# A change to a kernel

A Trainium2 kernel in raw Bass. Each change is traced through the code before it is run; then its result is given, and at the end why.

## The inputs

The reference program's inputs, by name, type and shape:

~~~text
L0_attn_a_x: float32 [4, 512, 128]
L0_attn_a_W: float32 [400, 128]
L0_attn_b_Wi: float32 [128, 128]
L0_attn_b_Wf: float32 [128, 128]
L0_attn_b_Wg: float32 [128, 128]
L0_attn_b_conv_i: float32 [128, 4]
L0_attn_b_conv_f: float32 [128, 4]
L0_attn_b_g_norm_weight: float32 [128]
L0_attn_b_Wo: float32 [128, 128]
L0_ffn_gate_w: float32 [8, 128]
L0_ffn_expert_bias: float32 [8]
L0_ffn_w1: float32 [8, 128, 352]
L0_ffn_w2: float32 [8, 352, 128]
L0_ffn_w3: float32 [8, 128, 352]
~~~

## The kernel

This version passes the check below. Parts that the changes do not touch are left out, as marked.

~~~python
from contextlib import ExitStack
import concourse.bass as bass
from concourse import mybir
F32 = mybir.dt.float32
BF16 = mybir.dt.bfloat16
I32 = mybir.dt.int32
U32 = mybir.dt.uint32
ALU = mybir.AluOpType
ACT = mybir.ActivationFunctionType
AX = mybir.AxisListType
ADD, SUB, MUL = ALU.add, ALU.subtract, ALU.mult
P = 128
B, T, C = 4, 512, 128
NT = B * T // P
TB = T // P
H, HS = 16, 8
VW = HS + 1
GH = 4
NG = H // GH
GROUPS = B * NG
NE, HID = 8, 352
HC = [(0, 128), (128, 128), (256, 96)]
HP = P * len(HC)
TOPK = 2
HT = NT // 2
JOBS = 24
LN_EPS = 1e-5
LOG_EPS = 1e-7
CONV_K = 4
# ... lines 30 to 33 left out
UNITS = 10
# ... lines 35 to 39 left out
PLAN = unit_plan()
# ... lines 41 to 47 left out
def build(nc, x, W, Wi, Wf, Wg, conv_i, conv_f, gnw, Wo, gate_w, ebias, w1, w2, w3, out):
# ... lines 49 to 54 left out
    with ExitStack() as ctx:
        def sb(name, shape, dt=F32):
            return ctx.enter_context(nc.sbuf_tensor(name, shape, dt))
        def sem(name):
            return ctx.enter_context(nc.semaphore(name))
        ps = ctx.enter_context(nc.psum_tensor("ps", [P, 8, 512], F32))
# ... lines 61 to 63 left out
        ones = sb("ones", [P, P])
        trib = sb("trib", [P, P], BF16)
        onesb = sb("onesb", [P, P], BF16)
# ... lines 67 to 72 left out
        mhalf = sb("mhalf", [P, HT])
        ebt = sb("ebt", [P, NE])
        WT = sb("WT", [P, 3 * C + H])
        gwT = sb("gwT", [P, NE])
        xt = sb("xt", [P, NT, C])
        xh = sb("xh", [P, NT, C])
        xT = sb("xT", [P, NT * P])
# ... lines 80 to 91 left out
        s_dve = sem("s_dve")
# ... lines 93 to 98 left out
        s_xT = sem("s_xT")
        s_out = sem("s_out")
        count = {"dve": 0, "act": 0, "pool": 0}
        def link(ins, sems={"dve": s_dve, "act": s_act, "pool": s_pool}, engs={"dve": nc.vector, "act": nc.scalar, "pool": nc.gpsimd}, who="dve"):
            count[who] += 1
            ins.then_inc(sems[who], 1)
            engs[who].wait_ge(sems[who], count[who])
        def bc(ap, shape):
            return ap.to_broadcast(shape)
        def norm_stats(n, hf):
            v = nc.vector
            t = range(HT * hf, HT * hf + HT)
            for i in t:
                ins = v.bn_stats(st6[:, i, :], xt[:, i, :])
            link(ins)
            for i in t:
                ins = v.bn_aggr(mv[:, i, :], st6[:, i, :])
            ins.then_inc(s_var, 1)
        def norm_root(n, hf):
            g = nc.gpsimd
            t = slice(HT * hf, HT * hf + HT)
            g.wait_ge(s_var, 2 * n + hf + 1)
            link(g.tensor_scalar(lnv[:, t], mv[:, t, 1], LN_EPS, None, ADD), who="pool")
            g.tensor_tensor(lnr[:, t], lnv[:, t], mhalf[:, :], ALU.pow).then_inc(s_std, 1)
        def norm_apply(n, hf):
            v = nc.vector
            if n:
                v.wait_ge(s_xTp, 4 * n - 2 + 2 * hf)
            v.wait_ge(s_std, 2 * n + hf + 1)
            for i in range(HT * hf, HT * hf + HT):
                v.tensor_scalar(xh[:, i, :], xt[:, i, :], mv[:, i, 0:1], lnr[:, i:i + 1], SUB, MUL).then_inc(s_norm, 1)
        def turn_tensor(n, c, bank):
            pe = nc.tensor
            pe.wait_ge(s_norm, NT * n + 4 * c + 4)
            for k in range(4):
                i = 4 * c + k
                ins = pe.transpose(ps[:, bank, P * k:P * k + P], xh[:, i, :], ident[:, :])
            ins.then_inc(s_xTp, 1)
        def turn_scalar(n, c, bank):
            a = nc.scalar
            a.wait_ge(s_xTp, 4 * n + c + 1)
            a.activation(xT[:, 512 * c:512 * c + 512], ps[:, bank, :], ACT.Copy).then_inc(s_xT, 1)
# ... lines 141 to 153 left out
        first = sb("first", [P, NE])
# ... lines 155 to 157 left out
        slots = sb("slots", [P, 2, TOPK, HT], U32)
        jobf = sb("jobf", [P, JOBS])
        job_expert = sb("job_expert", [P, 2, JOBS], I32)
# ... lines 161 to 194 left out
        OT = asb("OT", [P, 7, P])
# ... lines 196 to 233 left out
        s_Y = sem("s_Y")
        s_xa = sem("s_xa")
        BK_S, BK_D, BK_OFF, BK_DIA, BK_T = 0, 3, 5, 6, 7
# ... lines 237 to 334 left out
        def proj_tensor(b):
# ... lines 336 to 349 left out
            for t in range(TB):
                i = TB * b + t
                ins = pe.matmul(ps[:, 4 + t // 2, 256 * (t % 2):256 * (t % 2) + C + H], xT[:, P * i:P * i + P],
                                WT[:, 2 * C:3 * C + H], start=True, stop=True)
            ins.then_inc(s_vzp, 1)
        def gates_tensor(hf):
# ... lines 356 to 360 left out
            for o, m in ((0, tri), (HT * H, ones)):
                ins = pe.matmul(ps[:, 6, o:o + HT * H], m[:, :], lg[:, HT * hf:HT * hf + HT, :].rearrange("p t h -> p (t h)"),
# ... lines 363 to 365 left out
            for b in range(2 * hf, 2 * hf + 2):
# ... lines 367 to 370 left out
                for i in range(TB):
                    ins = pe.transpose(ps[0:H, 7, P * i:P * i + P], Gt[:, b, i, :], ident[:, :])
# ... lines 373 to 498 left out
        LAG = 4
        LAST = UNITS * (GROUPS + 2) + LAG + 4
        def at(U, offset, stage, width=1):
# ... lines 502 to 504 left out
        def scores_tensor(G, u):
# ... lines 506 to 520 left out
            if kind == "diag":
                for j in range(TB):
                    ins = block(P * j, P, r, j, P * j)
            elif kind == "far":
                block(0, 384, r, 0, P)
                ins = block(384, P, r, 2, 3 * P)
            else:
                block(0, 256, r, 1, 2 * P)
                ins = block(256, 256, r + 1, 1, 2 * P)
            ins.then_inc(s_S, 1)
# ... lines 531 to 541 left out
        def sums_tensor(G, n):
# ... lines 543 to 545 left out
            if n == 0:
                pe.wait_ge(s_vp, len(PAIR) * (b + 1))
                pe.wait_ge(s_Q, UNITS * (G + 1))
                if G:
                    pe.wait_ge(s_Oo, G)
            if n == NOFF:
                pe.wait_ge(s_PD, GH * (G + 1))
# ... lines 553 to 555 left out
            for r in range(GH):
                u, col = block_at(r, i, j)
                ins = pe.matmul(ps[32 * r:32 * r + VW, bank, P * i:P * i + P], vp[:, b % 2, n, GH * g + r, :],
                                PP[:, G % 2, u, col:col + P], start=(n in (0, NOFF)), stop=False, skip_group_check=True)
            ins.then_inc(s_pv, 1)
        def turn_sums_tensor(G, part2):
            pe = nc.tensor
            if part2:
                pe.wait_ge(s_Y, 2 * G + 1)
                pe.wait_ge(s_Od, G + 1)
            else:
                pe.wait_ge(s_Oo, G + 1)
                if G:
                    pe.wait_ge(s_Y, 2 * G)
            for k in range(4) if part2 else range(3):
                ins = pe.transpose(ps[:, BK_T, P * k:P * k + P], OT[:, (3 if part2 else 0) + k, :], ident[:, :])
            ins.then_inc(s_OT, 1)
        def heads_tensor():
            pe = nc.tensor
            pe.wait_ge(s_gT, B)
            pe.wait_ge(s_vz, 2 * B)
# ... lines 577 to 579 left out
            for U in range(LAST):
                if U < UNITS * GROUPS:
                    scores_tensor(*divmod(U, UNITS))
# ... lines 583 to 589 stand in the diff
            for k in (BK_OFF, BK_DIA):
                v.memset(ps[:, k, :], 0.0).then_inc(s_zb, 1)
            for U in range(LAST):
                if U < UNITS * GROUPS:
# ... lines 594 to 598 left out
                at(U, 2 * UNITS + LAG - 4, lambda G, n: take_sums_vector(G, False))
                at(U, 2 * UNITS + LAG, lambda G, n: take_sums_vector(G, True))
                at(U, 2 * UNITS + LAG - 1, lambda G, n: combine_vector(G, False))
                at(U, 2 * UNITS + LAG + 3, lambda G, n: combine_vector(G, True))
# ... lines 603 to 609 stand in the diff
            v.wait_ge(s_OT, 2 * G + 1 + part2)
            turned = ps[:, BK_T, :].rearrange("p (k r c) -> p k r c", r=GH, c=32)[:, :, :, 0:VW]
            hs = slice(GH * g, GH * g + GH)
            if not part2:
                v.tensor_tensor(tmp[:], turned[:, 0:3], bc(rowf[:, b, 1:TB, hs].unsqueeze(3), [P, 3, GH, VW]), MUL).then_inc(s_Y, 1)
                return
            v.wait_ge(s_Y, 2 * G + 1)
            link(v.tensor_copy(YS[:, 0, hs, :], turned[:, 0]))
            v.tensor_tensor(YS[:, 1:TB, hs, :], turned[:, 1:4], tmp[:], ADD).then_inc(s_Y, 1)
            v.wait_ge(s_Y, 2 * G + 2)
            if g == NG - 1:
# ... lines 621 to 623 left out
                v.tensor_tensor(xb, xb, YS[:, :, :, 0:HS], ADD).then_inc(s_xa, 1)
                v.wait_ge(s_xa, b + 1)
        def square_scalar(G, u):
# ... lines 627 to 630 left out
            if G >= 2 and u == 0:
                a.wait_ge(s_pv, UNITS * (G - 1))
            a.activation(PP[:, G % 2, u, :], A[:, U % 4, :], ACT.Square, bias=feps[:, b:b + 1]).then_inc(s_Q, 1)
# ... lines 634 to 640 left out
        def take_sums_vector(G, diagonal):
            v = nc.vector
            v.wait_ge(s_pv, UNITS * G + (UNITS if diagonal else NOFF))
# ... lines 644 to 649 left out
        def heads_scalar():
            a = nc.scalar
            a.wait_ge(s_fs, 2)
            for G in range(GROUPS):
                for u in range(UNITS):
# ... lines 655 to 661 stand in the diff
                for r in range(GH):
                    u = PLAN.index(("diag", r))
                    hh = GH * G + r
                    g.wait_ge(s_E, hh + 1)
# ... lines 666 to 672 stand in the diff
        rows = sb("rows", [P, 4, C])
        rowsT = sb("rowsT", [P, 2, P])
        silu = sb("silu", [P, 2, HP])
        hid = sb("hid", [P, 2, HP])
        ysb = sb("ysb", [P, 4, C])
# ... lines 678 to 680 left out
        s_rd = sem("s_rd")
        s_re = sem("s_re")
        s_M = sem("s_M")
        s_rank = sem("s_rank")
        s_slot = sem("s_slot")
        s_job = sem("s_job")
        s_rk = sem("s_rk")
        s_scat = [sem("s_scat0"), sem("s_scat1")]
        s_row = [sem(f"s_row{k}") for k in range(4)]
        s_rTp = sem("s_rTp")
        s_rT = sem("s_rT")
        s_AB = sem("s_AB")
# ... lines 693 to 696 left out
        s_yp = sem("s_yp")
        s_y = sem("s_y")
        s_yst = [sem(f"s_yst{k}") for k in range(4)]
        s_gat = [sem(f"s_gat{k}") for k in range(B)]
        s_xm = sem("s_xm")
        PJ = JOBS // 4
        def weights_sync():
            sp = nc.sync
            sp.wait_ge(s_part, PARTS * B)
            sp.wait_ge(s_gpart, GPARTS * B)
            sp.dma_start(w13[:, :, 0, 0:HID], w1.rearrange("e c h -> c e h")).then_inc(s_ww, 16)
            sp.dma_start(w13[:, :, 1, 0:HID], w3.rearrange("e c h -> c e h")).then_inc(s_ww, 16)
# ... lines 709 to 757 stand in the diff
            def e8(ap):
# ... lines 759 to 784 stand in the diff
                link(v.tensor_tensor(Q8[:], Q8[:], iom(), MUL))
                link(v.tensor_reduce(m2[:, :], Q8[:], AX.X, ALU.min))
                link(v.tensor_tensor(oh[:, k], iom(), e8(m2[:, :]), ALU.is_equal))
                if k == 0:
                    link(v.scalar_tensor_tensor(V8[:], oh[:, 0], NEG, V8[:], MUL, ADD))
                else:
# ... lines 791 to 800 stand in the diff
                link(v.tensor_tensor_scan(cumE[:].rearrange("p e t -> p (e t)"), carry1[:].rearrange("p e t -> p (e t)"),
                                          totE[:].rearrange("p e t -> p (e t)"), 0.0, MUL, ADD))
                link(v.tensor_tensor(cmp16[:], bc(cumE[:, :, HT - 1:HT], [P, NE, HT]), bc(io128[:, :].unsqueeze(1), [P, NE, HT]), ALU.is_gt))
                link(v.tensor_reduce(tiles[:, :], cmp16[:], AX.X, ADD))
                link(v.tensor_tensor_scan(ends[:, :], ones[:, 0:NE], tiles[:, :], 0.0, MUL, ADD))
                link(v.tensor_tensor(first[:, :], ends[:, :], tiles[:, :], SUB))
                link(v.tensor_scalar(first[:, :], first[:, :], float(P), None, MUL))
# ... lines 808 to 814 stand in the diff
                if m >= 2:
                    v.wait_ge(s_xm, m - 1)
                link(v.tensor_copy(slots[:, hf], slotf[:]))
                link(v.tensor_tensor(cmpj[:], bc(iojob[:, :].unsqueeze(2), [P, JOBS, NE]), bc(ends[:, :].unsqueeze(1), [P, JOBS, NE]), ALU.is_ge))
# ... lines 819 to 825 stand in the diff
            g = nc.gpsimd
# ... lines 827 to 841 stand in the diff
                g.wait_ge(s_slot, TOPK * (m + 1))
                g.wait_ge(s_job, m + 1)
                g.wait_ge(s_zero, 32)
            g.indirect_dma_start(xr[hf], bass.IndirectOffsetOnAxis(ap=slots[:, hf, k, i:i + 1], axis=0),
                                 xs[k][:, HT * hf + i, :], None).then_inc(s_scat[hf], 16)
        def gather_pool(m):
            g, hf = nc.gpsimd, m % 2
            for k in range(4):
                g.wait_ge(s_yst[k], 16 * PJ * (m + 1))
            for i in range(HT):
                for k in range(TOPK):
                    g.indirect_dma_start(xs[k][:, HT * hf + i, :], None, yr[hf],
                                         bass.IndirectOffsetOnAxis(ap=slots[:, hf, k, i:i + 1], axis=0)).then_inc(s_gat[2 * hf + i // TB], 16)
        def add_vector(m):
            v, hf = nc.vector, m % 2
            for b in range(2 * hf, 2 * hf + 2):
                t = slice(TB * b, TB * b + TB)
                v.wait_ge(s_gat[b], 16 * TOPK * TB * (m // 2 + 1))
                link(v.tensor_tensor(xh[:, t, :], xs[0][:, t, :], xh[:, t, :], ADD))
                ins = v.tensor_tensor(xt[:, t, :], xt[:, t, :], xh[:, t, :], ADD)
            ins.then_inc(s_xm, 1)
            v.wait_ge(s_xm, m + 1)
        def looped(eng, step, lo, hi, last):
            for s in range(4 * lo):
                step(s // 4, s % 4, s)
            with eng.Fori(lo, hi) as q:
                for k in range(4):
                    step(q, k, None)
            for s in range(4 * hi, last + 1):
                step(s // 4, s % 4, s)
        def before(q, k, d):
            return (q - (d - k + 3) // 4, (k - d) % 4)
        def after(q, k):
            return (q, k + 1) if k < 3 else (q + 1, 0)
        def jobs_sync(m):
            sp = nc.sync
            hf = m % 2
            sp.wait_ge(s_scat[hf], 16 * TOPK * HT * (m // 2 + 1))
            def load(q, k):
                sp.wait_ge(s_rTp, JOBS * m + 4 * q + k - 3)
                sp.dma_start(rows[:, k, :], xr[hf][bass.ds((4 * q + k) * P, P), :]).then_inc(s_row[k], 16)
            def store(q, k):
                sp.wait_ge(s_y, JOBS * m + 4 * q + k + 1)
                sp.dma_start(yr[hf][bass.ds((4 * q + k) * P, P), :], ysb[:, k, :]).then_inc(s_yst[k], 16)
            def step(q, k, s):
                if s is None or s < JOBS:
                    if s is None or m or s >= 4:
                        load(q, k)
                    else:
                        sp.dma_start(rows[:, k, :], xr[hf][P * k:P * k + P, :]).then_inc(s_row[k], 16)
                if s is None or s >= 5:
                    store(*before(q, k, 5))
            looped(sp, step, 2, PJ, JOBS + 4)
        def jobs_tensor(m):
            pe = nc.tensor
            hf = m % 2
            pe.wait_ge(s_job, m + 1)
            if m == 0:
                pe.wait_ge(s_ww, 16 * 5)
            def turn(q, k):
                J = JOBS * m + 4 * q + k
                pe.wait_ge(s_row[k], 16 * (PJ * m + q + 1))
                if m or not isinstance(J, int) or J >= 2:
                    pe.wait_ge(s_rT, J - 1)
                pe.transpose(ps[:, 5 + k % 2, 0:P], rows[:, k, :], ident[:, :]).then_inc(s_rTp, 1)
            def up(q, k):
                J = JOBS * m + 4 * q + k
                pe.wait_ge(s_wj, J + 1)
                pe.wait_ge(s_rT, J + 1)
                if m or not isinstance(J, int) or J >= 2:
                    pe.wait_ge(s_hid, J - 1)
                for w in range(2):
                    for c in range(len(HC)):
                        ins = pe.matmul(ps[:, 2 * (k % 2) + w, P * c:P * c + P],
                                        wj[:, k % 2, w, P * c:P * c + P], rowsT[:, k % 2, :],
                                        start=True, stop=True)
                    ins.then_inc(s_AB, 1)
            def down(q, k):
                e = pe.value_load(job_expert[0:1, hf, bass.ds(4 * q + k, 1)], min_val=0, max_val=NE - 1)
                J = JOBS * m + 4 * q + k
                pe.wait_ge(s_hid, J + 1)
                if m or not isinstance(J, int) or J >= 1:
                    pe.wait_ge(s_y, J)
                for c, (h0, hw) in enumerate(HC):
                    ins = pe.matmul(ps[:, 7, 0:P], hid[0:hw, k % 2, P * c:P * c + P], w2s[0:hw, bass.ds(e, 1), c, :].squeeze(1),
# ... lines 927 to 932 stand in the diff
                    up(q, k)
# ... lines 934 to 958 stand in the diff
                if m or not isinstance(J, int) or J >= 2:
                    v.wait_ge(s_AB, 2 * (J - 1))
                v.tensor_copy(wj[:, k % 2, :, :].rearrange("p w h -> p (w h)"),
                              w13[:, bass.ds(e, 1), :, :].rearrange("p e w h -> p (e w h)")).then_inc(s_wj, 1)
            def mix(q, k):
                J = JOBS * m + 4 * q + k
                v.wait_ge(s_silu, J + 1)
                v.wait_ge(s_AB, 2 * J + 2)
# ... lines 967 to 1010 stand in the diff
        s_gg = sem("s_gg")
        s_osq = sem("s_osq")
        s_og = sem("s_og")
        s_ho = sem("s_ho")
        s_osb = sem("s_osb")
        s_ms = sem("s_ms")
        s_rt = sem("s_rt")
# ... lines 1018 to 1143 stand in the diff
            proj_sync()
            fill_sync()
            sp.wait_ge(s_fill, 64)
# ... lines 1147 to 1151 left out
            sp.wait_ge(s_xa, B)
# ... lines 1153 to 1155 left out
            for hf in range(2):
                sp.wait_ge(s_xm, hf + 3)
                sp.dma_start(out_rows[:, HT * hf:HT * hf + HT, :], xt[:, HT * hf:HT * hf + HT, :]).then_inc(s_out, 16)
            sp.wait_ge(s_out, 32)
        @block.gpsimd
        def _(g):
# ... lines 1162 to 1173 stand in the diff
        def _(a):
            for hf in range(2):
                proj_scalar(2 * hf)
                proj_scalar(2 * hf + 1)
# ... lines 1178 to 1191 stand in the diff
            for hf in range(2):
                proj_tensor(2 * hf)
# ... lines 1194 to 1207 stand in the diff
            for hf in range(2):
                norm_stats(0, hf)
                norm_apply(0, hf)
            for hf in range(2):
# ... lines 1212 to 1217 left out
                gate_rows_vector(2 * hf)
                if hf == 0:
                    for k in range(5, 10):
# ... lines 1221 to 1234 stand in the diff
        'L0_attn_b_conv_f', 'L0_attn_b_g_norm_weight', 'L0_attn_b_Wo', 'L0_ffn_gate_w', 'L0_ffn_expert_bias',
        'L0_ffn_w1', 'L0_ffn_w2', 'L0_ffn_w3']
def kernel(**inputs):
# ... lines 1238 to 1251 left out
~~~

## The check

Each version is built for the chip and then run in the instruction-level simulator with its race detector on. The run must end, and the outputs must be finite and agree with the reference within bounds. A version can fail by a data race, a semaphore race, a deadlock, NaN or inf, wrong values, a read of memory that it has not written, or a refusal by the build. The simulator fills memory that was never written with NaN and refuses most reads of bytes that still belong to an earlier tile.

## Change 1, to the kernel above

~~~diff
--- before.py
+++ after.py
@@ -583,7 +583,7 @@
                 at(U, UNITS + LAG, lambda G, n: sums_tensor(G, n), UNITS)
                 at(U, 2 * UNITS + LAG - 2, lambda G, n: turn_sums_tensor(G, False))
                 at(U, 2 * UNITS + LAG + 2, lambda G, n: turn_sums_tensor(G, True))
-                prepare_tensor(0, U)
+                prepare_heads_tensor(U)
         def heads_vector():
             v = nc.vector
             v.wait_ge(s_vz, 2 * B)
@@ -603,7 +603,8 @@
                 b, k = divmod(U - 1, UNITS * NG)
                 if b + 1 < B and k % 2 == 0 and k < 20:
                     parts_vector(b + 1, k // 2)
-                prepare_vector(0, U)
+                for stage in stages_at(IN_HEADS, U):
+                    prepare_vector(0, stage)
         def combine_vector(G, part2):
             v = nc.vector
             b, g = divmod(G, NG)
@@ -655,7 +656,8 @@
                     if PLAN[u][0] == "diag":
                         gate_scalar(G, PLAN[u][1])
                     square_scalar(G, u)
-                    prepare_scalar(0, UNITS * G + u)
+                    for stage in stages_at(IN_HEADS, UNITS * G + u):
+                        prepare_scalar(0, stage)
         def heads_pool():
             g = nc.gpsimd
             for G in range(GROUPS):
@@ -666,7 +668,7 @@
                     g.wait_ge(s_Q, UNITS * G + u + 1)
                     w = PP[:, G % 2, u, :]
                     g.tensor_tensor(w, w, E[:, hh % 4, :], MUL).then_inc(s_PD, 1)
-                    prepare_pool(0, UNITS * G + u)
+                    prepare_heads_pool(UNITS * G + u)
                 if G % NG == 1 and G // NG + 1 < B:
                     decayed_pool(G // NG + 1)
         att.close()
@@ -709,49 +711,56 @@
             sp.wait_ge(s_store, STORES * B)
             for k, (h0, hw) in enumerate(HC):
                 sp.dma_start(w2s[0:hw, :, k, :], w2[:, h0:h0 + hw, :].rearrange("e p c -> p e c")).then_inc(s_ww, 16)
-        PREP_STATS, PREP_APPLY, PREP_TURN, PREP_LOGITS = 98, 103, 109, 129
-        PREP_SOFTMAX, PREP_EXP, PREP_TOP, PREP_RANKS, PREP_SLOTS, PREP_SCALE = 130, 131, 133, 139, 140, 144
-        def turned_free(m):
-            if m == 0:
-                return lambda U: nc.tensor.wait_ge(s_Y, 2 * ((U - 2 * UNITS - LAG - 3) // UNITS + 1))
-            return lambda U: None
-        def prepare_tensor(m, U=None):
+        IN_HEADS = {"stats": 98, "apply": 103, "turn0": 109, "turn1": 119, "logits": 129, "softmax": 130, "exp": 131,
+                    "top": 133, "first": 134, "second": 136, "ranks": 139, "slots": 140, "experts": 142, "scale": 144}
+        IN_JOBS = {"stats": 0, "apply": 1, "turn0": 3, "turn1": 4, "logits": 5, "softmax": 5, "exp": 6, "top": 7,
+                   "first": 7, "second": 8, "ranks": 9, "slots": 10, "experts": 11, "scale": 11}
+        LO = 3
+        def prep_bank(m):
+            return ps[:, BK_T if m == 0 else 4, :]
+        def prepare_tensor(m, stage, U=None):
             pe = nc.tensor
             n, hf = 1 + 2 * (m // 2), m % 2
-            for k in range(2):
-                if U in (None, PREP_TURN + 10 * k):
-                    turned_free(m)(U)
-                    if U is None and k:
-                        pe.wait_ge(s_xT, 4 * n + 2 * hf + k)
-                    turn_tensor(n, 2 * hf + k, BK_T)
-            if U in (None, PREP_LOGITS):
-                turned_free(m)(U)
-                pe.wait_ge(s_xT, 4 * n + 2 * hf + 2)
+            first_turn = 4 * n + 2 * hf
+            if m == 0 and stage in ("turn0", "turn1", "logits", "ranks"):
+                pe.wait_ge(s_Y, 2 * ((U - 2 * UNITS - LAG - 3) // UNITS + 1))
+            if stage == "turn0":
+                if m:
+                    pe.wait_ge(s_rk, m)
+                turn_tensor(n, 2 * hf, BK_T if m == 0 else 4)
+            if stage == "turn1":
+                pe.wait_ge(s_xT, first_turn + 1)
+                turn_tensor(n, 2 * hf + 1, BK_T if m == 0 else 4)
+            if stage == "logits":
+                pe.wait_ge(s_xT, first_turn + 2)
                 for i in range(HT):
                     ii = HT * hf + i
-                    ins = pe.matmul(ps[:, BK_T, NE * i:NE * i + NE], xT[:, P * ii:P * ii + P], gwT[:, :], start=True, stop=True)
+                    ins = pe.matmul(prep_bank(m)[:, NE * i:NE * i + NE], xT[:, P * ii:P * ii + P], gwT[:, :], start=True, stop=True)
                 ins.then_inc(s_lgp, 1)
-            if U in (None, PREP_RANKS):
-                turned_free(m)(U)
+            if stage == "ranks":
                 pe.wait_ge(s_M, m + 1)
                 pe.wait_ge(s_const, NCONST)
                 flat = chosen[:].rearrange("p t e -> p (t e)")
-                pe.matmul(ps[:, BK_T, 0:64], trib[:, :], flat, start=True, stop=True)
-                pe.matmul(ps[:, BK_T, 64:128], onesb[:, :], flat, start=True, stop=True).then_inc(s_rank, 1)
-            for at_, s_, c in ((PREP_TURN + 2, s_xT, 4 * n + 2 * hf + 1), (PREP_TURN + 12, s_xT, 4 * n + 2 * hf + 2),
-                               (PREP_LOGITS + 2, s_rd, m + 1), (PREP_RANKS + 2, s_rk, m + 1)):
-                if U == at_:
-                    pe.wait_ge(s_, c)
-        def prepare_scalar(m, U=None):
+                pe.matmul(prep_bank(m)[:, 0:64], trib[:, :], flat, start=True, stop=True)
+                pe.matmul(prep_bank(m)[:, 64:128], onesb[:, :], flat, start=True, stop=True).then_inc(s_rank, 1)
+        def prepare_heads_tensor(U):
+            for stage, place in IN_HEADS.items():
+                if U == place:
+                    prepare_tensor(0, stage, U)
+            for stage, sem_, c in (("turn0", s_xT, 5), ("turn1", s_xT, 6), ("logits", s_rd, 1), ("ranks", s_rk, 1)):
+                if U == IN_HEADS[stage] + 2:
+                    nc.tensor.wait_ge(sem_, c)
+        def prepare_scalar(m, stage):
             a = nc.scalar
             n, hf = 1 + 2 * (m // 2), m % 2
-            for k in range(2):
-                if U in (None, PREP_TURN + 10 * k):
-                    turn_scalar(n, 2 * hf + k, BK_T)
-            if U in (None, PREP_EXP):
+            if stage in ("turn0", "turn1"):
+                turn_scalar(n, 2 * hf + int(stage[-1]), BK_T if m == 0 else 4)
+            if stage == "exp":
                 a.wait_ge(s_rd, m + 1)
                 a.activation(L8[:], L8[:], ACT.Exp).then_inc(s_re, 1)
-        def prepare_vector(m, U=None):
+        def stages_at(places, s):
+            return [stage for stage, place in places.items() if place == s]
+        def prepare_vector(m, stage):
             v = nc.vector
             n, hf = 1 + 2 * (m // 2), m % 2
             ht = slice(HT * hf, HT * hf + HT)
@@ -759,26 +768,28 @@
                 return bc(ap.unsqueeze(2), [P, HT, NE])
             def iom():
                 return bc(iom8[:, :].unsqueeze(1), [P, HT, NE])
-            if U in (None, PREP_STATS):
+            if stage == "stats":
+                if m >= 2:
+                    v.wait_ge(s_xr, HT * (hf + 1))
                 norm_stats(n, hf)
-            if U in (None, PREP_APPLY):
+            if stage == "apply":
                 norm_apply(n, hf)
-            if U in (None, PREP_SOFTMAX):
+            if stage == "softmax":
                 v.wait_ge(s_lgp, m + 1)
                 if m == 0:
                     v.wait_ge(s_eb, 16)
                     v.wait_ge(s_const, NCONST)
-                lgt = ps[:, BK_T, 0:64].rearrange("p (t e) -> p t e", e=NE)
+                lgt = prep_bank(m)[:, 0:64].rearrange("p (t e) -> p t e", e=NE)
                 link(v.tensor_reduce(m1[:, :], lgt, AX.X, ALU.max))
                 v.tensor_tensor(L8[:], lgt, e8(m1[:, :]), SUB).then_inc(s_rd, 1)
-            if U in (None, PREP_TOP):
+            if stage == "top":
                 v.wait_ge(s_re, m + 1)
                 link(v.tensor_reduce(m1[:, :], L8[:], AX.X, ADD))
                 link(v.reciprocal(m1[:, :], m1[:, :]))
                 link(v.tensor_tensor(L8[:], L8[:], e8(m1[:, :]), MUL))
                 link(v.tensor_tensor(V8[:], L8[:], bc(ebt[:, :].unsqueeze(1), [P, HT, NE]), ADD))
             for k in range(TOPK):
-                if U not in (None, PREP_TOP + 1 + 2 * k):
+                if stage != ("first", "second")[k]:
                     continue
                 link(v.tensor_reduce(m1[:, :], V8[:], AX.X, ALU.max))
                 link(v.tensor_tensor(Q8[:], V8[:], e8(m1[:, :]), ALU.is_equal))
@@ -791,10 +802,10 @@
                     v.tensor_tensor(chosen[:], oh[:, 0], oh[:, 1], ADD).then_inc(s_M, 1)
                 link(v.tensor_tensor(Q8[:], oh[:, k], L8[:], MUL))
                 link(v.tensor_reduce(wts[:, k, :], Q8[:], AX.X, ADD))
-            if U in (None, PREP_SLOTS):
+            if stage == "slots":
                 v.wait_ge(s_rank, m + 1)
-                rank = ps[:, BK_T, 0:64].rearrange("p (t e) -> p t e", e=NE)
-                tot = ps[:, BK_T, 64:128].rearrange("p (t e) -> p e t", e=NE)
+                rank = prep_bank(m)[:, 0:64].rearrange("p (t e) -> p t e", e=NE)
+                tot = prep_bank(m)[:, 64:128].rearrange("p (t e) -> p e t", e=NE)
                 v.tensor_copy(base[:], rank)
                 v.tensor_copy(totE[:], tot).then_inc(s_rk, 1)
                 v.wait_ge(s_rk, m + 1)
@@ -808,7 +819,7 @@
                 link(v.tensor_tensor(cumE[:], cumE[:], totE[:], SUB))
                 link(v.tensor_tensor(cumE[:], cumE[:], bc(first[:, :].unsqueeze(2), [P, NE, HT]), ADD))
                 link(v.tensor_tensor(base[:], base[:], cumE[:].rearrange("p e t -> p t e"), ADD))
-            if U in (None, PREP_SLOTS + 2):
+            if stage == "experts":
                 for k in range(TOPK):
                     link(v.tensor_tensor(Q8[:], oh[:, k], base[:], MUL))
                     link(v.tensor_reduce(slotf[:, k, :], Q8[:], AX.X, ADD))
@@ -819,7 +830,7 @@
                 link(v.tensor_reduce(jobf[:, :], cmpj[:], AX.X, ADD))
                 link(v.tensor_scalar(jobf[:, :], jobf[:, :], float(NE - 1), None, ALU.min))
                 v.tensor_copy(job_expert[:, hf, :], jobf[:, :]).then_inc(s_job, 1)
-            if U in (None, PREP_SCALE):
+            if stage == "scale":
                 for k in range(TOPK):
                     v.tensor_tensor(xs[k][:, ht, :], xh[:, ht, :], bc(wts[:, k, :].unsqueeze(2), [P, HT, C]), MUL).then_inc(s_slot, 1)
         def pad_pool():
@@ -827,15 +838,16 @@
             g.wait_ge(s_part, PARTS * B)
             g.wait_ge(s_gpart, GPARTS * B)
             g.memset(w13[:, :, :, HID:HP], 0.0).then_inc(s_pad, 1)
-        def prepare_pool(m, U=None):
-            n, hf = 1 + 2 * (m // 2), m % 2
-            if U is None or UNITS * 9 + 7 == U:
-                norm_root(n, hf)
-            if U is None or U >= UNITS * 14 + 2:
-                turn = 0 if U is None else GH * (U // UNITS - 14) + [u for u in range(UNITS) if PLAN[u][0] == "diag"].index(U % UNITS) - 1
-                todo = range(TOPK * HT) if U is None else range(3 * turn, min(3 * turn + 3, TOPK * HT))
-                for r in todo:
-                    scatter_pool(m, *divmod(r, TOPK), first=(r == 0))
+        def prepare_heads_pool(U):
+            if U == UNITS * 9 + 7:
+                norm_root(1, 0)
+            if U >= UNITS * 14 + 2:
+                turn = GH * (U // UNITS - 14) + [u for u in range(UNITS) if PLAN[u][0] == "diag"].index(U % UNITS) - 1
+                for r in range(3 * turn, min(3 * turn + 3, TOPK * HT)):
+                    scatter_pool(0, *divmod(r, TOPK), first=(r == 0))
+        def scatters_pool(m):
+            for r in range(TOPK * HT):
+                scatter_pool(m, *divmod(r, TOPK), first=(r == 0))
         def scatter_pool(m, i, k, first):
             g, hf = nc.gpsimd, m % 2
             if first:
@@ -927,6 +939,8 @@
                                     start=(c == 0), stop=(c == len(HC) - 1))
                 ins.then_inc(s_yp, 1)
             def step(q, k, s):
+                for stage in stages_at(IN_JOBS, s) if hf == 0 else []:
+                    prepare_tensor(m + 1, stage)
                 if s is None or s < JOBS - 1:
                     turn(*after(q, k))
                 if s is None or s < JOBS:
@@ -934,25 +948,41 @@
                 if s is None or 1 <= s:
                     down(*before(q, k, 1))
             turn(0, 0)
-            looped(pe, step, 1, PJ - 1, JOBS)
+            looped(pe, step, 1 if hf else LO, PJ - 1, JOBS)
         def jobs_scalar(m):
-            a = nc.scalar
-            def step(q, k, s):
+            a, hf = nc.scalar, m % 2
+            def take_rows(q, k):
+                J = JOBS * m + 4 * q + k
+                a.wait_ge(s_rTp, J + 1)
+                if m or not isinstance(J, int) or J >= 2:
+                    a.wait_ge(s_AB, 2 * (J - 1))
+                a.activation(rowsT[:, k % 2, :], ps[:, 5 + k % 2, 0:P], ACT.Copy).then_inc(s_rT, 1)
+            def gate(q, k):
                 J = JOBS * m + 4 * q + k
                 a.wait_ge(s_AB, 2 * J + 1)
                 if m or not isinstance(J, int) or J >= 2:
                     a.wait_ge(s_hid, J - 1)
                 a.activation(silu[:, k % 2, :], ps[:, 2 * (k % 2), 0:HP], ACT.Silu).then_inc(s_silu, 1)
-            looped(a, step, 1, PJ, JOBS - 1)
+            def take_out(q, k):
+                J = JOBS * m + 4 * q + k
+                a.wait_ge(s_yp, J + 1)
+                if m or not isinstance(J, int) or J >= 4:
+                    a.wait_ge(s_yst[k], 16 * (PJ * m + q))
+                a.activation(ysb[:, k, :], ps[:, 7, 0:P], ACT.Copy).then_inc(s_y, 1)
+            def step(q, k, s):
+                for stage in stages_at(IN_JOBS, s) if hf == 0 else []:
+                    prepare_scalar(m + 1, stage)
+                if s is None or s < JOBS - 1:
+                    take_rows(*after(q, k))
+                if s is None or s < JOBS:
+                    gate(q, k)
+                if s is None or s >= 1:
+                    take_out(*before(q, k, 1))
+            take_rows(0, 0)
+            looped(a, step, 1 if hf else LO, PJ - 1, JOBS)
         def jobs_vector(m):
             v = nc.vector
             hf = m % 2
-            def take_rows(q, k):
-                J = JOBS * m + 4 * q + k
-                v.wait_ge(s_rTp, J + 1)
-                if m or not isinstance(J, int) or J >= 2:
-                    v.wait_ge(s_AB, 2 * (J - 1))
-                v.tensor_copy(rowsT[:, k % 2, :], ps[:, 5 + k % 2, 0:P]).then_inc(s_rT, 1)
             def take_weights(q, k):
                 e = v.value_load(job_expert[0:1, hf, bass.ds(4 * q + k, 1)], min_val=0, max_val=NE - 1)
                 J = JOBS * m + 4 * q + k
@@ -967,44 +997,35 @@
                 if m or not isinstance(J, int) or J >= 2:
                     v.wait_ge(s_yp, J - 1)
                 v.tensor_tensor(hid[:, k % 2, :], silu[:, k % 2, :], ps[:, 2 * (k % 2) + 1, 0:HP], MUL).then_inc(s_hid, 1)
-            def take_out(q, k):
-                J = JOBS * m + 4 * q + k
-                v.wait_ge(s_yp, J + 1)
-                if m or not isinstance(J, int) or J >= 4:
-                    v.wait_ge(s_yst[k], 16 * (PJ * m + q))
-                v.tensor_copy(ysb[:, k, :], ps[:, 7, 0:P]).then_inc(s_y, 1)
             def step(q, k, s):
                 if s is None or s < JOBS - 1:
-                    take_rows(*after(q, k))
                     take_weights(*after(q, k))
-                if s is None or s < JOBS:
-                    mix(q, k)
-                if s is None or s >= 1:
-                    take_out(*before(q, k, 1))
+                mix(q, k)
+                for stage in stages_at(IN_JOBS, s) if hf == 0 else []:
+                    prepare_vector(m + 1, stage)
+            v.wait_ge(s_job, m + 1)
             if m == 0:
                 v.wait_ge(s_ww, 16 * 5)
                 v.wait_ge(s_pad, 1)
-            take_rows(0, 0)
             take_weights(0, 0)
-            looped(v, step, 1, PJ - 1, JOBS)
+            looped(v, step, 1 if hf else LO, PJ - 1, JOBS - 1)
         win = sb("win", [P, 3, C])
         wout = sb("wout", [P, C])
-        cw = sb("cw", [P, 2, CONV_K])
+        cw = sb("cw", [P, 2, C, CONV_K])
+        wtap = sb("wtap", [P, 2, CONV_K, C])
         gn = sb("gn", [P, 1])
-        cv = sb("cv", [P, 2, 2, T])
         sg = sb("sg", [P, 2, 4, T])
         gi = sb("gi", [P, 2, T])
         rec = sb("rec", [P, 2, T])
         gg = sb("gg", [P, 2, T])
         osq = sb("osq", [P, 2, T])
         og = sb("og", [P, 2, T])
-        osb = sb("osb", [P, NT, C])
-        msq = sb("msq", [P, NT])
-        rms = sb("rms", [P, NT])
+        osb = sb("osb", [P, 2, T])
+        msq = sb("msq", [P, B, TB])
+        rms = sb("rms", [P, B, TB])
         s_wh = sem("s_wh")
+        s_wtap = sem("s_wtap")
         s_raw = sem("s_raw")
-        s_tap = sem("s_tap")
-        s_cv = sem("s_cv")
         s_sig = sem("s_sig")
         s_gi = sem("s_gi")
         s_rec = sem("s_rec")
@@ -1018,126 +1039,104 @@
         s_xr = sem("s_xr")
         def rec_sync():
             sp = nc.sync
-            for k, w in enumerate((Wi, Wf, Wg)):
+            for k, w in enumerate((Wf, Wi, Wg)):
                 sp.dma_start(win[:, k, :], w).then_inc(s_wh, 16)
             sp.dma_start(wout[:, :], Wo).then_inc(s_wh, 16)
-            sp.dma_start(cw[:, 0, :], conv_i).then_inc(s_wh, 16)
-            sp.dma_start(cw[:, 1, :], conv_f).then_inc(s_wh, 16)
+            for k, w in enumerate((conv_f, conv_i)):
+                sp.dma_start(cw[:, k, :, :].rearrange("p c n -> p (c n)"), w.rearrange("c n -> (c n)").partition_broadcast(P)).then_inc(s_wh, 16)
             sp.dma_start(gn[:, :], gnw.rearrange("(d a) -> d a", a=1)).then_inc(s_wh, 16)
+        def taps_pool():
+            g = nc.gpsimd
+            g.wait_ge(s_wh, 16 * 7)
+            for k in range(2):
+                for tap in range(CONV_K):
+                    g.tensor_tensor(wtap[:, k, tap, :], win[:, k, :], cw[:, k, :, tap], MUL).then_inc(s_wtap, 1)
         def raw_bank(b, k):
-            return ps[:, 6 if k == 2 else 2 + k, :]
-        def square_bank(hf):
-            return ps[:, 1 if hf else 7, :]
-        def rec_tensor():
+            return ps[:, 5 * (b % 2) + k, :]
+        REC_T = 3
+        def project_tensor(b):
             pe = nc.tensor
-            pe.wait_ge(s_wh, 16 * 7)
-            def project(b):
-                pe.wait_ge(s_xT, 8 + b + 1)
-                if b:
-                    pe.wait_ge(s_gg, b)
-                    pe.wait_ge(s_cv, 2 * b)
-                for k in range(3):
-                    pe.matmul(raw_bank(b, k), win[:, k, :], xT[:, T * b:T * b + T], start=True, stop=True).then_inc(s_raw, 1)
-            def finish(b):
-                pe.wait_ge(s_og, b + 1)
-                pe.wait_ge(s_osq, b + 1)
-                if b >= 2:
-                    pe.wait_ge(s_osb, b - 1)
-                for t in range(TB):
-                    pe.matmul(ps[:, 4 + b % 2, P * t:P * t + P], og[:, b % 2, P * t:P * t + P], wout[:, :], start=True, stop=True)
-                for t in range(TB):
-                    i = TB * b + t
-                    ins = pe.matmul(square_bank(b // 2)[:, i:i + 1], osq[:, b % 2, P * t:P * t + P], ones[:, 0:1], start=True, stop=True)
-                ins.then_inc(s_ho, 1)
-            for b in range(B):
-                if b >= 2:
-                    pe.wait_ge(s_xT, 8 + b - 1)
-                turn_tensor(2, b, b % 2)
-                project(b)
-                if b:
-                    finish(b - 1)
-            finish(B - 1)
-        def rec_scalar():
+            if b:
+                pe.wait_ge(s_xT, 8 + b)
+            turn_tensor(2, b, REC_T)
+            pe.wait_ge(s_xT, 8 + b + 1)
+            if b == 0:
+                pe.wait_ge(s_wtap, 2 * CONV_K)
+            if b >= 2:
+                pe.wait_ge(s_ms, b - 1)
+                pe.wait_ge(s_osb, b - 1)
+            for k in range(2):
+                for d in range(CONV_K):
+                    ins = pe.matmul(raw_bank(b, k)[:, d:T], wtap[:, k, CONV_K - 1 - d, :], xT[:, T * b:T * b + T - d],
+                                    start=(d == 0), stop=(d == CONV_K - 1))
+                ins.then_inc(s_raw, 1)
+            pe.matmul(raw_bank(b, 2), win[:, 2, :], xT[:, T * b:T * b + T], start=True, stop=True).then_inc(s_raw, 1)
+        def finish_tensor(b):
+            pe = nc.tensor
+            pe.wait_ge(s_og, b + 1)
+            pe.wait_ge(s_osq, b + 1)
+            for t in range(TB):
+                pe.matmul(raw_bank(b, 1)[:, P * t:P * t + P], og[:, b % 2, P * t:P * t + P], wout[:, :], start=True, stop=True)
+            for t in range(TB):
+                ins = pe.matmul(raw_bank(b, 0)[:, t:t + 1], osq[:, b % 2, P * t:P * t + P], ones[:, 0:1], start=True, stop=True)
+            ins.then_inc(s_ho, 1)
+        def sigmoids_scalar(b):
             a = nc.scalar
-            for b in range(B):
-                turn_scalar(2, b, b % 2)
-                for k in range(2):
-                    a.wait_ge(s_raw, 3 * b + k + 1)
-                    if b >= 2 and k == 0:
-                        a.wait_ge(s_gi, b - 1)
-                    a.activation(cv[:, b % 2, k, :], raw_bank(b, k), ACT.Identity,
-                                 scale=cw[:, k, CONV_K - 1:CONV_K]).then_inc(s_tap, 1)
-                a.wait_ge(s_raw, 3 * b + 3)
-                if b >= 2:
-                    a.wait_ge(s_gg, b - 1)
-                    a.wait_ge(s_rec, b - 1)
-                a.activation(sg[:, b % 2, 3, :], raw_bank(b, 2), ACT.Sigmoid).then_inc(s_sig, 1)
-                a.wait_ge(s_cv, 2 * b + 2)
-                a.activation(sg[:, b % 2, 2, :], cv[:, b % 2, 0, :], ACT.Sigmoid).then_inc(s_sig, 1)
-                a.activation(sg[:, b % 2, 1, :], cv[:, b % 2, 1, :], ACT.Sigmoid, scale=-1.0).then_inc(s_sig, 1)
-                a.activation(sg[:, b % 2, 0, :], cv[:, b % 2, 1, :], ACT.Sigmoid).then_inc(s_sig, 1)
-                a.wait_ge(s_rec, b + 1)
-                if b >= 2:
-                    a.wait_ge(s_ho, b - 1)
-                a.activation(osq[:, b % 2, :], rec[:, b % 2, :], ACT.Square).then_inc(s_osq, 1)
-                if b:
-                    take_out_scalar(b - 1)
-            take_out_scalar(B - 1)
-        def take_out_scalar(b):
-            nc.scalar.wait_ge(s_ho, b + 1)
-            nc.scalar.activation(osb[:, TB * b:TB * b + TB, :].rearrange("p t c -> p (t c)"), ps[:, 4 + b % 2, :], ACT.Copy).then_inc(s_osb, 1)
-        def rec_vector():
-            v = nc.vector
-            v.wait_ge(s_wh, 16 * 7)
-            for b in range(B):
-                if b % 2 == 0:
-                    add_vector(b // 2)
-                    norm_stats(2, b // 2)
-                    norm_apply(2, b // 2)
-                for k in range(2):
-                    v.wait_ge(s_tap, 2 * b + k + 1)
-                    for tap in range(CONV_K - 1):
-                        d = CONV_K - 1 - tap
-                        acc = cv[:, b % 2, k, d:T]
-                        ins = v.scalar_tensor_tensor(acc, raw_bank(b, k)[:, 0:T - d], cw[:, k, tap:tap + 1], acc, MUL, ADD)
-                        if tap < CONV_K - 2:
-                            link(ins)
-                    ins.then_inc(s_cv, 1)
-                v.wait_ge(s_sig, 4 * b + 1)
-                if b >= 2:
-                    v.wait_ge(s_og, b - 1)
-                v.scalar_tensor_tensor(gg[:, b % 2, :], raw_bank(b, 2), gn[:, 0:1], sg[:, b % 2, 3, :], MUL, MUL).then_inc(s_gg, 1)
-                v.wait_ge(s_sig, 4 * b + 4)
-                v.wait_ge(s_cv, 2 * b + 2)
-                link(v.tensor_tensor(gi[:, b % 2, :], cv[:, b % 2, 0, :], sg[:, b % 2, 2, :], MUL))
-                v.tensor_tensor(gi[:, b % 2, :], gi[:, b % 2, :], sg[:, b % 2, 1, :], MUL).then_inc(s_gi, 1)
-                v.wait_ge(s_gi, b + 1)
-                if b >= 2:
-                    v.wait_ge(s_osq, b - 1)
-                v.tensor_tensor_scan(rec[:, b % 2, :], sg[:, b % 2, 0, :], gi[:, b % 2, :], 0.0, MUL, ADD).then_inc(s_rec, 1)
-            for hf in range(2):
-                t = slice(HT * hf, HT * hf + HT)
-                v.wait_ge(s_ho, 2 * hf + 2)
-                v.tensor_scalar(msq[:, t], square_bank(hf)[:, t], 1.0 / C, LN_EPS, MUL, ADD).then_inc(s_ms, 1)
-                v.wait_ge(s_rt, hf + 1)
-                v.wait_ge(s_osb, 2 * hf + 2)
-                for i in range(HT * hf, HT * hf + HT):
-                    v.scalar_tensor_tensor(xt[:, i, :], osb[:, i, :], rms[:, i:i + 1], xt[:, i, :], MUL, ADD).then_inc(s_xr, 1)
-            v.wait_ge(s_xr, NT)
-        def rec_pool():
+            turn_scalar(2, b, REC_T)
+            a.wait_ge(s_raw, 3 * b + 1)
+            if b >= 2:
+                a.wait_ge(s_rec, b - 1)
+                a.wait_ge(s_gg, b - 1)
+            a.activation(sg[:, b % 2, 1, :], raw_bank(b, 0), ACT.Sigmoid, scale=-1.0).then_inc(s_sig, 1)
+            a.activation(sg[:, b % 2, 0, :], raw_bank(b, 0), ACT.Sigmoid).then_inc(s_sig, 1)
+            a.wait_ge(s_raw, 3 * b + 2)
+            a.activation(sg[:, b % 2, 2, :], raw_bank(b, 1), ACT.Sigmoid).then_inc(s_sig, 1)
+            a.wait_ge(s_raw, 3 * b + 3)
+            a.activation(sg[:, b % 2, 3, :], raw_bank(b, 2), ACT.Sigmoid).then_inc(s_sig, 1)
+        def squares_scalar(b):
+            a = nc.scalar
+            a.wait_ge(s_rec, b + 1)
+            if b >= 2:
+                a.wait_ge(s_ho, b - 1)
+            a.activation(osq[:, b % 2, :], rec[:, b % 2, :], ACT.Square).then_inc(s_osq, 1)
+        def take_output_scalar(b):
+            a = nc.scalar
+            a.wait_ge(s_ho, b + 1)
+            if b >= 2:
+                a.wait_ge(s_xr, TB * (b - 1))
+            a.activation(osb[:, b % 2, :], raw_bank(b, 1), ACT.Copy).then_inc(s_osb, 1)
+        def recur_vector(b):
+            v = nc.vector
+            v.wait_ge(s_sig, 4 * b + 3)
+            link(v.tensor_tensor(gi[:, b % 2, :], raw_bank(b, 1), sg[:, b % 2, 2, :], MUL))
+            v.tensor_tensor(gi[:, b % 2, :], gi[:, b % 2, :], sg[:, b % 2, 1, :], MUL).then_inc(s_gi, 1)
+            v.wait_ge(s_gi, b + 1)
+            if b >= 2:
+                v.wait_ge(s_osq, b - 1)
+                v.wait_ge(s_og, b - 1)
+            v.tensor_tensor_scan(rec[:, b % 2, :], sg[:, b % 2, 0, :], gi[:, b % 2, :], 0.0, MUL, ADD).then_inc(s_rec, 1)
+            v.wait_ge(s_sig, 4 * b + 4)
+            v.scalar_tensor_tensor(gg[:, b % 2, :], raw_bank(b, 2), gn[:, 0:1], sg[:, b % 2, 3, :], MUL, MUL).then_inc(s_gg, 1)
+        def output_vector(b):
+            v = nc.vector
+            v.wait_ge(s_ho, b + 1)
+            v.tensor_scalar(msq[:, b, :], raw_bank(b, 0)[:, 0:TB], 1.0 / C, LN_EPS, MUL, ADD).then_inc(s_ms, 1)
+            v.wait_ge(s_rt, b + 1)
+            v.wait_ge(s_osb, b + 1)
+            for t in range(TB):
+                i = TB * b + t
+                v.scalar_tensor_tensor(xt[:, i, :], osb[:, b % 2, P * t:P * t + P], rms[:, b, t:t + 1], xt[:, i, :], MUL, ADD).then_inc(s_xr, 1)
+        def product_pool(b):
             g = nc.gpsimd
-            for b in range(B):
-                if b % 2 == 0:
-                    norm_root(2, b // 2)
-                g.wait_ge(s_gg, b + 1)
-                g.wait_ge(s_rec, b + 1)
-                if b >= 2:
-                    g.wait_ge(s_ho, b - 1)
-                g.tensor_tensor(og[:, b % 2, :], rec[:, b % 2, :], gg[:, b % 2, :], MUL).then_inc(s_og, 1)
-            for hf in range(2):
-                t = slice(HT * hf, HT * hf + HT)
-                g.wait_ge(s_ms, hf + 1)
-                g.tensor_tensor(rms[:, t], msq[:, t], mhalf[:, :], ALU.pow).then_inc(s_rt, 1)
+            g.wait_ge(s_gg, b + 1)
+            g.wait_ge(s_rec, b + 1)
+            if b >= 2:
+                g.wait_ge(s_ho, b - 1)
+            g.tensor_tensor(og[:, b % 2, :], rec[:, b % 2, :], gg[:, b % 2, :], MUL).then_inc(s_og, 1)
+        def rms_pool(b):
+            g = nc.gpsimd
+            g.wait_ge(s_ms, b + 1)
+            g.tensor_tensor(rms[:, b, :], msq[:, b, :], mhalf[:, 0:TB], ALU.pow).then_inc(s_rt, 1)
         block = ctx.enter_context(nc.Block())
         @block.sync
         def _(sp):
@@ -1162,12 +1161,25 @@
             const_pool()
             heads_pool()
             pad_pool()
-            prepare_pool(1)
+            norm_root(1, 1)
+            taps_pool()
+            scatters_pool(1)
             gather_pool(0)
+            norm_root(2, 0)
             gather_pool(1)
-            rec_pool()
-            prepare_pool(2)
-            prepare_pool(3)
+            product_pool(0)
+            norm_root(2, 1)
+            product_pool(1)
+            rms_pool(0)
+            product_pool(2)
+            rms_pool(1)
+            norm_root(3, 0)
+            product_pool(3)
+            rms_pool(2)
+            rms_pool(3)
+            scatters_pool(2)
+            norm_root(3, 1)
+            scatters_pool(3)
             gather_pool(2)
             gather_pool(3)
         @block.scalar
@@ -1178,14 +1190,25 @@
                 gates_scalar(hf)
                 decays_scalar(hf)
             heads_scalar()
-            prepare_scalar(1)
             jobs_scalar(0)
             jobs_scalar(1)
-            rec_scalar()
-            for m in (2, 3):
-                prepare_scalar(m)
-            for m in (2, 3):
-                jobs_scalar(m)
+            sigmoids_scalar(0)
+            sigmoids_scalar(1)
+            squares_scalar(0)
+            take_output_scalar(0)
+            sigmoids_scalar(2)
+            squares_scalar(1)
+            take_output_scalar(1)
+            sigmoids_scalar(3)
+            squares_scalar(2)
+            take_output_scalar(2)
+            squares_scalar(3)
+            prepare_scalar(2, "turn0")
+            prepare_scalar(2, "turn1")
+            prepare_scalar(2, "exp")
+            take_output_scalar(3)
+            jobs_scalar(2)
+            jobs_scalar(3)
         @block.tensor
         def _(pe):
             weights_tensor()
@@ -1194,14 +1217,21 @@
                 proj_tensor(2 * hf + 1)
                 gates_tensor(hf)
             heads_tensor()
-            prepare_tensor(1)
             jobs_tensor(0)
             jobs_tensor(1)
-            rec_tensor()
-            for m in (2, 3):
-                prepare_tensor(m)
-            for m in (2, 3):
-                jobs_tensor(m)
+            project_tensor(0)
+            project_tensor(1)
+            finish_tensor(0)
+            project_tensor(2)
+            finish_tensor(1)
+            project_tensor(3)
+            finish_tensor(2)
+            for stage in ("turn0", "turn1", "logits"):
+                prepare_tensor(2, stage)
+            finish_tensor(3)
+            prepare_tensor(2, "ranks")
+            jobs_tensor(2)
+            jobs_tensor(3)
         @block.vector
         def _(v):
             v.wait_ge(s_x, 64)
@@ -1221,14 +1251,29 @@
                         parts_vector(0, k)
                 gate_rows_vector(2 * hf + 1)
             heads_vector()
-            prepare_vector(1)
             jobs_vector(0)
             jobs_vector(1)
-            rec_vector()
-            for m in (2, 3):
-                prepare_vector(m)
-            for m in (2, 3):
-                jobs_vector(m)
+            for hf in range(2):
+                add_vector(hf)
+                norm_stats(2, hf)
+                norm_apply(2, hf)
+                if hf == 0:
+                    recur_vector(0)
+                    recur_vector(1)
+            output_vector(0)
+            recur_vector(2)
+            output_vector(1)
+            recur_vector(3)
+            for stage in ("stats", "apply"):
+                prepare_vector(2, stage)
+            output_vector(2)
+            for stage in ("softmax", "top", "first", "second"):
+                prepare_vector(2, stage)
+            output_vector(3)
+            for stage in ("slots", "experts", "scale"):
+                prepare_vector(2, stage)
+            jobs_vector(2)
+            jobs_vector(3)
             add_vector(2)
             add_vector(3)
 _INS = ['L0_attn_a_x', 'L0_attn_a_W', 'L0_attn_b_Wi', 'L0_attn_b_Wf', 'L0_attn_b_Wg', 'L0_attn_b_conv_i',
~~~

### Trace

1. Diff by hunk.
- Heads: `prepare_*` calls become stage-named calls with `IN_HEADS`; the numbers 98 to 144 are kept.
- Prep functions: router work for m≥1 moves from bank 7 to bank 4. Stages for m=1 and m=3 run inside jobs 0 and 2 at `IN_JOBS` steps; new `s_xr` and `s_rk` waits.
- Jobs: `rowsT` and `ysb` evacuations move from Vector to Scalar; Vector gains `s_job`; LO=3.
- Recurrence: `cv` removed, `cw` widened, `wtap` added, `osb` halved, `msq`/`rms` reshaped; banks are 5*(b%2)+k, with 3 for turns. `s_tap`/`s_cv` go, `s_wtap` comes.
- Engine programs are reordered.

2. Space: `cv` gave back 8192 bytes per partition and `osb` 4096. `wtap` takes 4096 and `cw` grows by 4064. The total falls.

3. Heads for m=0. Old places: 109 and 119, 129, 130, 131, 133, 134 and 136, 139, 140, 142, 144; the dictionary repeats them. The trailing waits stay: `s_xT` 5 and 6, `s_rd` 1, `s_rk` 1. `stages_at` is defined after `heads_vector` but before the blocks call it, so the name resolves.

4. Loop counts. JOBS=24, PJ=6. Scalar with hf=0: s=0..11, Fori 3..4 (jobs 12..19), s=20..24. At s=24 `before(6,0,1)` is (5,3), job 23. `take_rows` covers job 0 plus 1..23. Vector runs s=0..23 with 24 mixes. All prep places are at most 11, below 4*LO=12, and `s=None` matches none. No stage is lost.

5. Can Scalar's new chain cycle? At step s it needs `s_rTp` s+2 from PE's `turn(s+1)`, first in PE's step s. `gate(s)` needs up(s), whose `s_rT` s+1 came from Scalar step s-1. `take_out(s-1)` needs down(s-1), which needs `s_hid` s from Vector step s-1 and `s_y` s-1 from Scalar step s-1. No cycle. Overwrites: bank 5/6 by `pe.wait_ge(s_rT, J - 1)`, bank 7 by `pe.wait_ge(s_y, J)`, `ysb` by `s_yst[k]`.

6. m=1 stages in jobs 0.
- Vector step 0: stats bring `s_var` to 4. The pool's `norm_root(1, 1)` follows `pad_pool`, giving `s_std` 4; Vector step 1 applies after `s_xTp` 4 and brings `s_norm` to 32.
- PE step 3: `s_rk` 1, `s_norm` 28, `s_xTp` 7; Scalar step 3 makes `s_xT` 7. PE step 4 wants 7, step 5 wants 8, which is Scalar's step 4.
- Vector softmax at step 5 follows PE's logits at step 5; Scalar exp at 6 wants `s_rd` 2; top at 7 wants `s_re` 2.
- PE ranks at step 9 wants `s_M` 2 from Vector step 8; slots at 10 wants `s_rank` 2.
Every wait points to an earlier step or to the front of the same step. Up uses banks 0-3, turns 5-6, down 7, so bank 4 is prep's alone; ranks overwrites logits only after `s_M`, which Vector raises after reading them.

7. First use of job buffers. Vector now begins with `take_weights(0, 0)` without `take_rows`. Are `job_expert` and the weights ready? `v.wait_ge(s_job, m + 1)`, `s_ww` 80 and `s_pad` stand in front. Scalar's `rowsT` write waits for `s_rTp`, itself behind a row DMA.

8. `taps_pool` waits `s_wh` 112 before `scatters_pool(1)`. If `rec_sync` followed `jobs_sync(1)`, that would be a cycle through `s_scat[1]`. The exact Sync lines are left out. The three missing lines after `sp.wait_ge(s_xa, B)` are too few for two job loops split by a call, though a conditional inside one loop is not excluded. Nothing printed shows a cycle.

9. Tap algebra. `wtap = win * cw`, with `cw` broadcast over partitions as [c,tap]. Tap 3-d multiplies x[t-d], landing in columns d:512; d=0 starts and covers all 512, so columns 1, 2 and 3 onward are accumulated after being written. This equals the old projection followed by the tap sum. Bank 0 is now f, bank 1 i: sigmoid(-f), sigmoid(f), sigmoid(i) land in slots 1, 0, 2 as the consumers expect. The last matmul stops over 3:512 only; the Trainium skill says `last_mm` has no effect in hardware. `gn` and `wout` reads follow `s_wtap`, hence `s_wh`.

10. Recurrence order. Vector add 0, stats, apply need pool gather 0 then `norm_root(2, 0)`: matched. PE projects 0 and 1 (`s_norm` 36, 40). Recur 0 and 1 complete without the pool. Pool gather 1 frees add 1; product 0 has `s_gg` 1, then `norm_root(2, 1)` gives `s_std` 6.
Output 0: `s_ho` 1 from finish 0, `s_rt` 1 after product 1. Project 2 needs `s_ms` 1 and `s_osb` 1; both precede it. Recur 2 then releases product 2, so `rms_pool(1)` follows output 1's `s_ms` 2. Finish 1 needs squares 1, after sigmoids 2, whose project 2 is earlier on PE. Project 3 needs counts of 2; recur 3 follows.
Stats m=2: `s_xr` 8 after outputs 0 and 1; pool gives `s_std` 7. Output 2 needs `s_rt` 3, after product 3 (recur 3 is done). Scalar turn0, turn1, exp meet PE's logits and Vector's softmax; finish 3 and `take_output_scalar(3)` follow, then output 3, then ranks and slots. No cycle.

11. Recurrence memory. Could Scalar and Vector read one bank together? Vector's bank 1 read waits `s_sig` 4b+3, after Scalar's read of it; bank 2 waits 4b+4. Finish writes banks 0 and 1 only after `s_og`, which implies `s_rec`, hence all their reads. `sg` reuse waits `s_rec` and `s_gg`; `rec` and `gg` wait `s_osq` and `s_og`; `osb` waits `s_xr` 4(b-1). `og` and `osq` wait `s_ho`.

12. Jobs 2 after the recurrence: turn into bank 5 waits `s_row`, behind the m=2 scatter, behind `s_slot`, behind output 3, which had read bank 5 and waited for `s_osb` 4. m=3: stats want `s_xr` 16, and pool `norm_root(3, 1)` sits between scatters 2 and 3, so `s_std` 8 arrives. `slots[:, 1]` is rewritten after `s_xm` 2.
`first_turn` is 12 and 14, equal to the twelve earlier turns, plus two.

13. Weighing. Shared counters `s_var`, `s_std`, `s_xTp`, `s_xT` advance in the same order on both sides. The riskiest new access is PE's bank 4 prep amid the jobs. Residual doubt lies in the unseen place of `rec_sync` and the shrinking accumulation ranges. The forecast is a pass.

Verdict before the run: it passes the check (chance of passing: 85 in 100).

### Result

The version passed the check.

## Why change 1 passed

A near version failed with a data race:

~~~text
RaceCondition: Single-core race (core 0)
READ(job_expert) without proper synchronization with prior op WRITE(job_expert) which is DVE instruction #792, but this READ is only synchronized with DVE instructions through #791.
Prior Instruction I-10527 : DVE TensorCopy wait:S[s_dve]>=166 out=[dt.int32@job_expert_set:[[48, 128], [1, 24]]] in=[dt.float32@jobf_set:[[24, 128], [1, 24]]]  update:S[s_job]++1
Current Instruction I-10531 : DVE TensorLoad out=[R[DVE_tmp_load_job_expert_10530]] in=[dt.int32@job_expert_set:[[48, 1], [1, 1]]] 
~~~

From that version to this one:

~~~diff
--- before.py
+++ after.py
@@ -1004,4 +1004,5 @@
                 for stage in stages_at(IN_JOBS, s) if hf == 0 else []:
                     prepare_vector(m + 1, stage)
+            v.wait_ge(s_job, m + 1)
             if m == 0:
                 v.wait_ge(s_ww, 16 * 5)
~~~

The weakest place is Vector's first read of `job_expert`. In the old order `jobs_vector` began with `take_rows(0, 0)`, whose `v.wait_ge(s_rTp, J + 1)` followed PE's transpose, itself behind `pe.wait_ge(s_job, m + 1)`. So Vector's own write was known complete before `value_load`. The change moves `take_rows` to Scalar, and that wait leaves Vector's stream. The new `v.wait_ge(s_job, m + 1)` restores the order directly.

The near version lacks exactly that line. Its message names the pair: I-10527, the TensorCopy into `job_expert` that updates `s_job`, is DVE instruction #792; I-10531, a DVE TensorLoad of `job_expert`, is synchronized only through #791. The copy ends "experts"; only the "scale" instructions, which raise `s_slot` and are not waited on by Vector, need stand between. The close ids make the entry to `jobs_vector(2)` likely; the message does not name the half. At that entry `s_ww` and `s_pad` are not waited on at all.

The rule comes from the message and agrees with the Trainium skill's Vector engine page: program order on one engine does not make a read after a write safe. Its stale reads were measured on other instructions; this register load on a chip is not run.

The trace in hindsight. The forecast was right. Step 7 decided it: it saw Vector begin with `take_weights(0, 0)` and closed `job_expert` with `v.wait_ge(s_job, m + 1)`, the very line the near version lacks. It did not name the lost `s_rTp` chain.

Step 5 is false in "first in PE's step s": in jobs 0 and 2 `prepare_tensor` stands before `turn` at steps 3, 4, 5 and 9; step 6 orders those waits, so no cycle follows. The other recounted numbers hold.

Step 8 rested on left-out Sync lines; the pass settles that no cycle arose there, and that the checker accepts the shrinking accumulation ranges of step 9. Step 13 named bank 4 as riskiest; the near failure lay in `job_expert`.

To carry over. When work moves to another engine, list the waits that leave with it and check whether one also ordered the old engine's own earlier write before its next read, here a `value_load` of an index that the same engine wrote.
